# A change to a kernel

A Trainium2 kernel in raw Bass. Each change is traced through the code before it is run; then its result is given, and at the end why.

## The inputs

From the reference program:

~~~python
kernel_name = 'mk_lm_tower_d1_tok_ids1024_r4_f4419e'
~~~

The reference program's inputs, by name, type and shape:

~~~text
x: int32 [64, 128]
L0_tok_emb: float32 [8000, 256]
L0_tok_Wq: float32 [256, 256]
L0_tok_bq: float32 [256]
L0_tok_Wk: float32 [256, 256]
L0_tok_bk: float32 [256]
L0_tok_Wv: float32 [256, 256]
L0_tok_bv: float32 [256]
L0_tok_Wo: float32 [256, 256]
L0_tok_bo: float32 [256]
L0_attn_B_w: float32 [64, 256]
L0_attn_C_w: float32 [256, 64]
L0_attn_gate_w: float32 [256, 256]
L0_attn_gate_b: float32 [256]
L0_attn_log_decay: float32 [256]
L0_ffn_weight: float32 [256, 256]
~~~

## The kernel

This version passes the check below. Parts that the changes do not touch are left out, as marked.

~~~python
from contextlib import ExitStack
import concourse.bass as bass
from concourse import mybir
fp32 = mybir.dt.float32
f32r = mybir.dt.float32r
i32 = mybir.dt.int32
ALU = mybir.AluOpType
ACT = mybir.ActivationFunctionType
AX = mybir.AxisListType
BATCH, SEQ = 64, 128
VOCAB, D = 8000, 256
HEADS = 16
HD = D // HEADS
STATE = 64
P = 128
C = D // P
PAIRS = BATCH // 2
STEPS = 8
HPS = 4
HP = HEADS // 2
VW = 32
EPS = 1e-5
SCALE = HD ** -0.5
def build(nc, x, emb, wqT, bq, wkT, bk, wvT, bv, woT, bo, b_w, c_wT, gate_wT, gate_b, log_decay, ffn_wT, out):
    ctx = ExitStack()
    with ctx:
        def sb(name, shape, dt=fp32):
            return ctx.enter_context(nc.sbuf_tensor(name, shape, dt))
        def bank(name):
            return ctx.enter_context(nc.psum_tensor(name, [P, 512], fp32))
        def sem(name):
            return ctx.enter_context(nc.semaphore(name))
        ident = sb("ident", [P, P])
        ones = sb("ones", [P, SEQ])
        neg_half = sb("neg_half", [P, 2])
        raw = [sb(f"raw{i}", [P, C, D]) for i in range(3)]
        wk, wq, wv, wg, wo, ws = ([sb(f"{n}{part}", [P, C, D], f32r) for part in "hl"]
                                  for n in ("wk", "wq", "wv", "wg", "wo", "ws"))
        wf_sign = sb("wf_sign", [P, C, D], f32r)
        bw_sb, cw_sb = sb("bw_sb", [STATE, D]), sb("cw_sb", [STATE, D])
        bq_raw, bk_col, gb_raw, ld_col = (sb(n, [P, C]) for n in ("bq_raw", "bk_col", "gb_raw", "ld_col"))
        bq_col, gb_col = sb("bq_col", [P, C]), sb("gb_col", [P, C])
        e_ld, e_ld1, decay = sb("e_ld", [P, C]), sb("e_ld1", [P, C]), sb("decay", [P, C])
        powers = sb("powers", [P, C, SEQ])
        bv_row, bo_row = sb("bv_row", [P, D]), sb("bo_row", [P, D])
        x_raw = sb("x_raw", [BATCH, SEQ], i32)
        x_wrap, x_sum, x_clip = (sb(n, [BATCH, SEQ]) for n in ("x_wrap", "x_sum", "x_clip"))
        tok_ids = sb("tok_ids", [P, BATCH], i32)
        id_col = [[sb(f"id_col{p}{b}", [P, 1], i32) for b in range(2)] for p in range(2)]
        x_emb = [[sb(f"x_emb{p}{b}", [P, D]) for b in range(2)] for p in range(2)]
        xT, ctxT, xn1T, xn2T = ([sb(f"{n}{part}", [P, C, 2, SEQ], f32r) for part in "hl"]
                                for n in ("xT", "ctxT", "xn1T", "xn2T"))
        k_high, k_low, q_high, q_low = (sb(n, [P, C, 2 * SEQ], f32r) for n in ("k_high", "k_low", "q_high", "q_low"))
        q_stack = [sb(f"q_stack{p}", [P, HP, 2 * SEQ], f32r) for p in range(2)]
# ... lines 55 to 62 left out
        h0 = [sb(f"h0{p}", [P, 2, D]) for p in range(2)]
        h1 = sb("h1", [P, 2, D])
        stats1, stats2 = sb("stats1", [P, 2, 6]), sb("stats2", [P, 2, 6])
        mv1, mv2 = sb("mv1", [P, 2, 2]), sb("mv2", [P, 2, 2])
        ve1, ve2 = sb("ve1", [P, 2]), sb("ve2", [P, 2])
        rs1, rs2 = sb("rs1", [P, 2]), sb("rs2", [P, 2])
        xn1, xn2 = sb("xn1", [P, 2, D]), sb("xn2", [P, 2, D])
        gate_tanh = sb("gate_tanh", [P, C, 2, SEQ])
        state_in = sb("state_in", [P, C, 2, SEQ])
        state = sb("state", [P, C, 2, SEQ])
        gated = sb("gated", [P, C, 2, SEQ])
        y = [sb(f"y{p}", [P, 2, D]) for p in range(2)]
        ps_s = [bank(f"ps_s{p}") for p in range(2)]
        ps_t = bank("ps_t")
        ps_c = bank("ps_c")
        g0, g1, g2, g3 = (bank(f"ps_g{i}") for i in range(4))
        stacked = [sem(f"stacked{p}") for p in range(2)]
# ... lines 80 to 82 left out
        w_loaded, small_loaded, x_loaded = sem("w_loaded"), sem("small_loaded"), sem("x_loaded")
        const_step, const_ready, ids_step, ids_fin = sem("const_step"), sem("const_ready"), sem("ids_step"), sem("ids_fin")
        ids_turned, ids_ready, wstate_mm, prep_step, prep_done = (sem("ids_turned"), sem("ids_ready"), sem("wstate_mm"),
                                                      sem("prep_step"), sem("prep_done"))
        exp_ld, act_prep = sem("exp_ld"), sem("act_prep")
        col_copied, rs1_done, rs2_done = sem("col_copied"), sem("rs1_done"), sem("rs2_done")
        gathered = [[sem(f"gathered{p}{b}") for b in range(2)] for p in range(2)]
        stored = [sem(f"stored{p}") for p in range(2)]
        pe_x, pe_k, pe_q, pe_v = sem("pe_x"), sem("pe_k"), sem("pe_q"), sem("pe_v")
        pe_scores, pe_pT, pe_pv = sem("pe_scores"), sem("pe_pT"), sem("pe_pv")
        pe_ctxrow, pe_ctxT, pe_o, pe_xn1T = sem("pe_ctxrow"), sem("pe_ctxT"), sem("pe_o"), sem("pe_xn1T")
        pe_gate, pe_state, pe_gated, pe_xn2T, pe_ffn = (sem("pe_gate"), sem("pe_state"), sem("pe_gated"),
                                                        sem("pe_xn2T"), sem("pe_ffn"))
        act_x, act_exp, act_pT, act_ctx = sem("act_x"), sem("act_exp"), sem("act_pT"), sem("act_ctx")
        act_ctxT, act_xn1T, act_tanh, act_xn2T = sem("act_ctxT"), sem("act_xn1T"), sem("act_tanh"), sem("act_xn2T")
        dve_max, dve_v, dve_inv, dve_ctx = (sem("dve_max"), sem("dve_v"), sem("dve_inv"),
                                                     sem("dve_ctx"))
        dve_h0, dve_st1, dve_mv1, dve_ve1, dve_xn1 = (sem("dve_h0"), sem("dve_st1"), sem("dve_mv1"), sem("dve_ve1"),
                                                      sem("dve_xn1"))
        dve_h1, dve_st2, dve_mv2, dve_ve2, dve_xn2 = (sem("dve_h1"), sem("dve_st2"), sem("dve_mv2"), sem("dve_ve2"),
                                                      sem("dve_xn2"))
        act_khi, act_qhi = sem("act_khi"), sem("act_qhi")
        dve_ctxlo = sem("dve_ctxlo")
        dve_klo, dve_qlo, dve_xlo, dve_xn1lo, dve_xn2lo = (sem("dve_klo"), sem("dve_qlo"), sem("dve_xlo"),
                                                           sem("dve_xn1lo"), sem("dve_xn2lo"))
        dve_in, dve_scan, dve_gated, dve_y = sem("dve_in"), sem("dve_scan"), sem("dve_gated"), sem("dve_y")
        block = ctx.enter_context(nc.Block())
        def exists(pair):
            return not isinstance(pair, int) or 0 <= pair < PAIRS
        def await_event(eng, semaphore, per, pair, nth):
            if exists(pair):
                eng.wait_ge(semaphore, pair * per + nth)
        def await_dma(eng, semaphore, pair, par):
            if exists(pair):
                eng.wait_ge(semaphore, pair * 8 + (16 - 8 * par))
        def await_stack(eng, pair, par):
            if exists(pair):
                eng.wait_ge(stacked[par], pair * 96 + (192 - 96 * par))
        def turns(eng, turn):
            for t in range(-2, 6):
                turn(t, t % 2)
            with eng.Fori(3, PAIRS // 2 - 1) as body:
                turn(body * 2, 0)
                turn(body * 2 + 1, 1)
            for t in range(PAIRS - 2, PAIRS + 4):
                turn(t, t % 2)
        def before(t, s, back):
            return (t, s - back) if s >= back else (t - 1, s - back + STEPS)
        @block.sync
        def _(sp):
            sp.dma_start(x_raw[:], x).then_inc(x_loaded, 16)
            chunked = [w.rearrange("(c p) o -> p c o", p=P)
                       for w in (wkT, wqT, wvT, gate_wT, ffn_wT, woT)]
            for i in range(3):
                sp.dma_start(raw[i][:], chunked[i]).then_inc(raw_loaded[i], 16)
            sp.dma_start(bw_sb[:], b_w).then_inc(w_loaded, 16)
            sp.dma_start(cw_sb[:], c_wT).then_inc(w_loaded, 16)
            for i in range(3):
                sp.wait_ge(w_low, i + 1)
                sp.dma_start(raw[i][:], chunked[3 + i]).then_inc(raw_loaded[i], 16)
            def turn(t, par):
                if exists(t - 4):
                    await_event(sp, dve_y, 1, t - 4, 1)
                    dst = out.rearrange("(n b) p d -> n p b d", b=2)[t - 4]
                    sp.dma_start(dst, y[par][:]).then_inc(stored[par], 16)
                if exists(t + 1):
                    nxt = 1 - par
                    if isinstance(t, int) and t < 1:
                        sp.wait_ge(zeroed, 2 * t + 4)
                    await_event(sp, pe_scores, STEPS, t - 1, STEPS)
                    for half_done, src, rows in ((act_khi, k_high, (0, HD)), (dve_klo, k_low, (2 * HD,))):
                        await_event(sp, half_done, C, t + 1, C)
                        for a in range(2):
                            for row in rows:
                                at = slice(64 * a + row, 64 * a + row + HD)
                                sp.dma_start(k_stack[nxt][at, :, a].bitcast(fp32),
                                             src[64 * a:64 * a + 64].bitcast(fp32)).then_inc(stacked[nxt], 16)
                    for half_done, src, rows in ((act_qhi, q_high, (0, 2 * HD)), (dve_qlo, q_low, (HD,))):
                        await_event(sp, half_done, C, t + 1, C)
                        for a in range(2):
                            for row in rows:
                                at = slice(64 * a + row, 64 * a + row + HD)
                                sp.dma_start(q_stack[nxt][at].bitcast(fp32),
                                             src[64 * a:64 * a + 64].bitcast(fp32)).then_inc(stacked[nxt], 16)
            turns(sp, turn)
            for par in range(2):
                sp.wait_ge(stored[par], 16 * (PAIRS // 2))
        @block.gpsimd
        def _(pool):
            nc.gpsimd.memset(ident[:], 0.0).then_inc(const_step, 1)
            pool.wait_ge(const_step, 1)
            nc.gpsimd.affine_select(out=ident[:], in_=ident[:], compare_op=ALU.not_equal, fill=1.0, base=0,
                                    pattern=[[-1, P]], channel_multiplier=1).then_inc(const_ready, 1)
            nc.gpsimd.memset(neg_half[:], -0.5).then_inc(const_step, 1)
            pool.wait_ge(const_step, 2)
            pool.wait_ge(ids_ready, 1)
            def copy_ids(pair, par):
                if not exists(pair):
                    return
                for b in range(2):
                    await_dma(pool, gathered[par][b], pair - 2, par)
                    nc.gpsimd.tensor_copy(id_col[par][b][:],
                                          tok_ids[:, bass.ds(pair * 2 + b, 1)]).then_inc(col_copied, 1)
                await_event(pool, col_copied, 2, pair, 2)
                await_event(pool, pe_x, 1, pair - 2, 1)
            def gather(pair, par):
                if not exists(pair):
                    return
                for b in range(2):
                    nc.gpsimd.indirect_dma_start(
                        x_emb[par][b][:], None, emb,
                        bass.IndirectOffsetOnAxis(ap=id_col[par][b][:], axis=0)).then_inc(gathered[par][b], 16)
            def turn(t, par):
                copy_ids(t + 2, par)
                if exists(t - 2):
                    await_event(pool, dve_ve1, 1, t - 2, 1)
                    await_event(pool, dve_xn1, 2, t - 3, 2)
                    nc.gpsimd.tensor_tensor(rs1[:], ve1[:], neg_half[:], ALU.pow).then_inc(rs1_done, 1)
                gather(t + 2, par)
                if exists(t - 3):
                    await_event(pool, dve_ve2, 1, t - 3, 1)
                    await_event(pool, dve_xn2, 2, t - 4, 2)
                    nc.gpsimd.tensor_tensor(rs2[:], ve2[:], neg_half[:], ALU.pow).then_inc(rs2_done, 1)
                if isinstance(t, int) and t < 0:
                    nc.gpsimd.memset(k_stack[par][:].bitcast(fp32), 0.0).then_inc(zeroed, 1)
                    nc.gpsimd.memset(q_stack[par][:].bitcast(fp32), 0.0).then_inc(zeroed, 1)
            turns(pool, turn)
        @block.scalar
        def _(act):
            for n, (dst, src) in enumerate(((bq_raw, bq), (bk_col, bk), (gb_raw, gate_b), (ld_col, log_decay))):
                act.dma_start(dst[:], src).then_inc(small_loaded, 16)
            act.dma_start(bv_row[:], bv.partition_broadcast(P)).then_inc(small_loaded, 16)
            act.dma_start(bo_row[:], bo.partition_broadcast(P)).then_inc(small_loaded, 16)
            act.wait_ge(small_loaded, 96)
            nc.scalar.activation(e_ld[:], ld_col[:], ACT.Exp, scale=-1.0).then_inc(exp_ld, 1)
            nc.scalar.mul(bq_col[:], bq_raw[:], SCALE).then_inc(act_prep, 1)
            nc.scalar.mul(gb_col[:], gb_raw[:], 0.5).then_inc(act_prep, 1)
            act.wait_ge(act_prep, 2)
            def high_part(dst, src):
                nc.scalar.copy(dst[:], src[:]).then_inc(w_high, 1)
            for i, w in enumerate((wk, wq, wv)):
                act.wait_ge(raw_loaded[i], 16)
# ... lines 225 to 234 left out
            def turn(t, par):
                def exponentials(s):
                    if exists(t):
                        await_event(act, dve_max, STEPS, t, s + 1)
                        p2, s2 = before(t, s, 2)
                        await_event(act, pe_pT, STEPS, p2, s2 + 1)
                        for j in range(HPS):
                            last = nc.scalar.activation(probs[s % 2][:, j], ps_s[s % 2][:, j * SEQ:j * SEQ + SEQ],
                                                        ACT.Exp, bias=neg_max[s % 2][:, j:j + 1])
                        last.then_inc(act_exp, 1)
                def move_probsT(s):
                    pair, st = before(t, s, 2)
                    if exists(pair):
                        await_event(act, pe_pT, STEPS, pair, st + 1)
                        await_event(act, pe_pv, STEPS, *after_two(pair, st))
                        nc.scalar.copy(probsT[st % 2][:], ps_t[:]).then_inc(act_pT, 1)
                def after_two(pair, st):
                    p2, s2 = before(pair, st, 2)
                    return p2, s2 + 1
                def move_ctx(pair, b):
                    if exists(pair):
                        await_event(act, pe_pv, STEPS, pair, 4 * b + 4)
                        await_event(act, pe_ctxrow, 2, pair - 1, b + 1)
                        nc.scalar.copy(ctx_raw[b][:], ps_c[:]).then_inc(act_ctx, 1)
                def move_block(pair, dst, src, filled, freed, done):
                    if exists(pair):
                        await_event(act, filled, 1, pair, 1)
                        await_event(act, freed, 1, pair - 1, 1)
                        nc.scalar.copy(dst[:], src[:]).then_inc(done, 1)
# ... lines 264 to 295 left out
                if exists(t - 2):
                    await_event(act, pe_gate, 1, t - 2, 1)
                    await_event(act, dve_gated, 1, t - 3, 1)
                    for c in range(C):
                        nc.scalar.activation(gate_tanh[:, c], g1[:, c * 256:c * 256 + 256], ACT.Tanh,
                                             bias=gb_col[:, c:c + 1], scale=0.5).then_inc(act_tanh, 1)
                move_probsT(7)
                move_block(t - 3, xn2T[0], g3, pe_xn2T, pe_ffn, act_xn2T)
                exponentials(7)
            turns(act, turn)
        @block.vector
        def _(dve):
            nc.vector.memset(ones[:], 1.0).then_inc(prep_step, 1)
            nc.vector.memset(powers[:, :, 0:1], 0.5).then_inc(prep_step, 1)
            nc.vector.memset(state[:, :, :, 0:1], 0.0).then_inc(prep_step, 1)
            for par in range(2):
                nc.vector.memset(v_aug[par][:], 0.0).then_inc(prep_step, 1)
            dve.wait_ge(prep_step, 5)
            for par in range(2):
                nc.vector.memset(v_aug[par][:, :, :, HD:HD + 1], 1.0).then_inc(prep_step, 1)
            dve.wait_ge(x_loaded, 16)
            nc.vector.tensor_scalar(x_wrap[:], x_raw[:], 0.0, float(VOCAB), ALU.is_lt, ALU.mult).then_inc(ids_step, 1)
# ... lines 318 to 323 left out
            def low_part(part, src, n):
                dve.wait_ge(w_high, n)
                nc.vector.tensor_tensor(part[1][:], src, part[0][:].bitcast(fp32), ALU.subtract).then_inc(w_low, 1)
# ... lines 327 to 334 left out
            dve.wait_ge(raw_loaded[1], 32)
            dve.wait_ge(w_low, 4)
            nc.vector.tensor_scalar(raw[0][:], raw[1][:], 0.0, None, ALU.is_lt).then_inc(prep_step, 1)
            dve.wait_ge(prep_step, 8)
            nc.vector.scalar_tensor_tensor(wf_sign[:], raw[1][:], 0.0, raw[0][:], ALU.is_gt,
                                           ALU.subtract).then_inc(prep_done, 1)
            dve.wait_ge(exp_ld, 1)
            nc.vector.tensor_scalar(e_ld1[:], e_ld[:], 1.0, None, ALU.add).then_inc(prep_step, 1)
            dve.wait_ge(prep_step, 9)
            nc.vector.reciprocal(decay[:], e_ld1[:]).then_inc(prep_step, 1)
            dve.wait_ge(prep_step, 10)
            for c in range(C):
                nc.vector.tensor_tensor_scan(powers[:, c, 1:SEQ], decay[:, c:c + 1].to_broadcast([P, SEQ - 1]),
                                             state[:, 0, 0, 0:1].to_broadcast([P, SEQ - 1]), powers[:, c, 0:1],
                                             ALU.mult, ALU.add).then_inc(prep_step, 1)
            dve.wait_ge(prep_step, 12)
            dve.wait_ge(small_loaded, 96)
            def turn(t, par):
                def maxima(s):
                    if exists(t):
                        await_event(dve, pe_scores, STEPS, t, s + 1)
                        p2, s2 = before(t, s, 2)
                        await_event(dve, act_exp, STEPS, p2, s2 + 1)
                        nc.vector.tensor_reduce(neg_max[s % 2][:], ps_s[s % 2][:].rearrange("p (h k) -> p h k", h=HPS),
                                                axis=AX.X, op=ALU.max, negate=True).then_inc(dve_max, 1)
                def low_features(pair, parts, block, high_done, freed, done):
                    if exists(pair):
                        await_event(dve, high_done, 1, pair, 1)
                        await_event(dve, freed, 1, pair - 1, 1)
                        nc.vector.tensor_tensor(parts[1][:].rearrange("p c b s -> p (c b s)"), block[:],
                                                parts[0][:].rearrange("p c b s -> p (c b s)").bitcast(fp32),
                                                ALU.subtract).then_inc(done, 1)
                def norm_stats(pair, h, done_h, stats, done_st):
                    await_event(dve, done_h, 1, pair, 1)
                    for b in range(2):
                        nc.vector.bn_stats(stats[:, b], h[:, b]).then_inc(done_st, 1)
                def await_stats(pair, done_st, used):
                    await_event(dve, used, 2, pair - 1, 2)
                    await_event(dve, done_st, 2, pair, 2)
                def norm_moments(stats, mv, ve, done_mv, done_ve, pair):
                    for b in range(2):
                        nc.vector.bn_aggr(mv[:, b], stats[:, b]).then_inc(done_mv, 1)
                    await_event(dve, done_mv, 2, pair, 2)
                    nc.vector.tensor_scalar(ve[:], mv[:, :, 1], EPS, None, ALU.add).then_inc(done_ve, 1)
                def norm_apply(pair, h, mv, rs, xn, rs_done, freed, done):
                    await_event(dve, rs_done, 1, pair, 1)
                    await_event(dve, freed, 1, pair - 1, 1)
                    for b in range(2):
                        nc.vector.tensor_scalar(xn[:, b], h[:, b], mv[:, b, 0:1], rs[:, b:b + 1],
                                                ALU.subtract, ALU.mult).then_inc(done, 1)
                def context_norm(b, block):
                    if exists(t - 1):
                        r = block[:].rearrange("p (h w) -> p h w", w=VW)
                        await_event(dve, pe_ctxrow, 2, t - 1, b + 1)
                        nc.vector.reciprocal(inv_sum[:, b], r[:, :, HD]).then_inc(dve_inv, 1)
                        await_event(dve, dve_inv, 2, t - 1, b + 1)
                        await_event(dve, pe_ctxT, 1, t - 2, 1)
                        nc.vector.tensor_tensor(ctx_tok[:, b].rearrange("p (h w) -> p h w", w=HD), r[:, :, 0:HD],
                                                inv_sum[:, b].unsqueeze(2).to_broadcast([P, HEADS, HD]),
                                                ALU.mult).then_inc(dve_ctx, 1)
                def split_low(low, block, bias, high, high_done, done):
                    await_event(dve, high_done, C, t + 1, C)
                    await_stack(dve, t, par)
                    for c in range(C):
                        nc.vector.scalar_tensor_tensor(low[:, c], block[:, c * 256:c * 256 + 256], bias[:, c:c + 1],
                                                       high[:, c].bitcast(fp32), ALU.add,
                                                       ALU.subtract).then_inc(done, 1)
                maxima(0)
                if exists(t - 2):
                    await_event(dve, pe_o, 1, t - 2, 1)
                    nc.vector.tensor_tensor(h0[par][:], g2[:].rearrange("p (b d) -> p b d", b=2),
                                            bo_row[:].unsqueeze(1).to_broadcast([P, 2, D]),
                                            ALU.add).then_inc(dve_h0, 1)
                    norm_stats(t - 2, h0[par], dve_h0, stats1, dve_st1)
                if exists(t - 3):
                    for c in range(C):
                        for b in range(2):
                            await_event(dve, dve_in, 1, t - 3, 1)
                            nc.vector.tensor_tensor_scan(state[:, c, b, 1:SEQ], ones[:, 0:SEQ - 1],
                                                         state_in[:, c, b, 0:SEQ - 1], 0.0,
                                                         ALU.mult, ALU.add).then_inc(dve_scan, 1)
                    await_event(dve, dve_scan, 4, t - 3, 4)
                    await_event(dve, act_tanh, 2, t - 3, 2)
                    await_event(dve, pe_gated, 1, t - 4, 1)
                    nc.vector.scalar_tensor_tensor(gated[:], gate_tanh[:], 1.0, state[:], ALU.add,
                                                   ALU.mult).then_inc(dve_gated, 1)
                if exists(t - 4):
                    await_event(dve, pe_ffn, 1, t - 4, 1)
                    await_dma(dve, stored[par], t - 6, par)
                    nc.vector.tensor_tensor(y[par][:].rearrange("p b d -> p (b d)"), g0[:],
# ... lines 425 to 441 left out
                if exists(t - 2):
                    norm_apply(t - 2, h0[par], mv1, rs1, xn1, rs1_done, pe_xn1T, dve_xn1)
                if exists(t - 3):
                    await_event(dve, pe_gated, 1, t - 3, 1)
                    await_event(dve, dve_y, 1, t - 4, 1)
                    nc.vector.tensor_tensor(h1[:].rearrange("p b d -> p (b d)"), g3[:],
                                            h0[1 - par][:].rearrange("p b d -> p (b d)"), ALU.add).then_inc(dve_h1, 1)
                maxima(3)
                if exists(t - 3):
                    norm_stats(t - 3, h1, dve_h1, stats2, dve_st2)
# ... lines 452 to 467 left out
                maxima(7)
                if exists(t - 2):
                    await_event(dve, pe_state, 1, t - 2, 1)
                    await_event(dve, dve_scan, 4, t - 3, 4)
                    nc.vector.tensor_tensor(state_in[:], g0[:].rearrange("p (c b k) -> p c b k", c=C, b=2),
                                            powers[:].unsqueeze(2).to_broadcast([P, C, 2, SEQ]),
                                            ALU.mult).then_inc(dve_in, 1)
                low_features(t - 3, xn2T, g3, act_xn2T, pe_ffn, dve_xn2lo)
            turns(dve, turn)
        @block.tensor
        def _(pe):
            def mm(dst, lhsT, rhs, first=True, last=True):
                return nc.tensor.matmul(dst, lhsT, rhs, start=first, stop=last)
# ... lines 481 to 487 left out
            pe.wait_ge(ids_ready, 1)
            pe.wait_ge(w_low, 6)
            pe.wait_ge(prep_done, 1)
            PARTS = ((0, 0), (0, 1), (1, 0))
            def feature_major(dst, weight, src, done):
                for c in range(C):
                    terms = [(k, w, x) for k in range(C) for w, x in PARTS]
                    for n, (k, w, x) in enumerate(terms):
                        last = mm(dst[:, c * 256:c * 256 + 256], weight[w][:, k, c * P:c * P + P],
                                  src[x][:, k].rearrange("p b s -> p (b s)"), n == 0, n == len(terms) - 1)
                last.then_inc(done, 1)
            def token_major(dst, weight, src, parts, done):
                for b in range(2):
                    terms = [(k, w, x) for k in range(C) for w, x in parts]
                    for n, (k, w, x) in enumerate(terms):
                        last = mm(dst[:, b * D:b * D + D], src[x][:, k, b], weight[w][:, k],
                                  n == 0, n == len(terms) - 1)
                last.then_inc(done, 1)
            def to_features(dst, src, done):
                for c in range(C):
                    for b in range(2):
                        at = (2 * c + b) * SEQ
                        last = nc.tensor.transpose(dst[:, at:at + SEQ], src(b)[:, c * P:c * P + P], ident[:])
                last.then_inc(done, 1)
            def turn(t, par):
                def scores(s):
                    if not exists(t):
                        return
                    b, g = divmod(s, 4)
                    if s == 0:
                        await_stack(pe, t, par)
                    for c in range(C):
                        last = mm(ps_s[s % 2][:, c * 256:c * 256 + 256], q_stack[par][:, 2 * g + c, b * SEQ:b * SEQ + SEQ],
                                  k_stack[par][:, 2 * g + c, :, b * SEQ:b * SEQ + SEQ])
                    last.then_inc(pe_scores, 1)
                def turn_probs(s):
                    pair, st = before(t, s, 2)
                    if not exists(pair):
                        return
                    await_event(pe, act_exp, STEPS, pair, st + 1)
                    p1, s1 = before(pair, st, 1)
                    await_event(pe, act_pT, STEPS, p1, s1 + 1)
                    for j in range(HPS):
                        last = nc.tensor.transpose(ps_t[:, j * SEQ:j * SEQ + SEQ], probs[st % 2][:, j], ident[:])
                    last.then_inc(pe_pT, 1)
# ... lines 533 to 548 left out
                def context_rows(b, dst):
                    await_event(pe, act_ctx, 2, t - 1, b + 1)
                    for g in range(4):
                        last = nc.tensor.transpose(dst[:, g * P:g * P + P], ctx_raw[b][:, g], ident[:])
                    last.then_inc(pe_ctxrow, 1)
                def await_first(*events):
                    for semaphore, per, pair, nth in events:
                        if exists(pair):
                            await_event(pe, semaphore, per, pair, nth)
                            return
                def attention(s):
                    turn_probs(s)
                    scores(s)
                    context(s)
# ... lines 563 to 565 left out
                    await_first((dve_in, 1, t - 3, 1), (dve_y, 1, t - 5, 1))
                    token_major(g0, [wf_sign], xn2T, [(0, 0), (0, 1)], pe_ffn)
                if exists(t - 1):
                    await_first((act_tanh, 2, t - 3, 2), (dve_klo, C, t, C))
                    context_rows(0, g1)
                attention(1)
                if exists(t):
                    await_first((dve_h0, 1, t - 2, 1), (dve_v, 1, t - 1, 1))
                    token_major(g2, wv, xT, PARTS, pe_v)
                attention(2)
                if exists(t + 1):
                    for b in range(2):
                        await_dma(pe, gathered[1 - par][b], t + 1, 1 - par)
                    await_first((dve_y, 1, t - 4, 1), (dve_in, 1, t - 3, 1), (dve_qlo, C, t, C))
                    to_features(g0, lambda b: x_emb[1 - par][b], pe_x)
                if exists(t - 3):
                    await_event(pe, dve_gated, 1, t - 3, 1)
                    for b in range(2):
                        for c in range(C):
                            at = (2 * b + c) * SEQ
                            last = nc.tensor.transpose(g3[:, at:at + SEQ], gated[:, c, b], ident[:])
                    last.then_inc(pe_gated, 1)
                attention(3)
                if exists(t - 1):
                    await_first((dve_v, 1, t, 1), (dve_h0, 1, t - 2, 1))
# ... lines 591 to 605 left out
                    to_features(g2, lambda b: ctx_tok[:, b], pe_ctxT)
                if exists(t - 2):
                    await_event(pe, dve_xn1lo, 1, t - 2, 1)
                    await_first((dve_klo, C, t + 1, C), (dve_ctx, 2, t - 1, 1), (act_tanh, 2, t - 3, 2))
                    feature_major(g1, wg, xn1T, pe_gate)
                attention(6)
                if exists(t - 2):
                    await_first((dve_qlo, C, t + 1, C), (dve_y, 1, t - 4, 1))
                    feature_major(g0, ws, xn1T, pe_state)
                if exists(t - 3):
                    await_event(pe, dve_xn2, 2, t - 3, 2)
                    to_features(g3, lambda b: xn2[:, b], pe_xn2T)
                attention(7)
# ... lines 619 to 622 left out
def kernel(x, L0_tok_emb, L0_tok_Wq, L0_tok_bq, L0_tok_Wk, L0_tok_bk, L0_tok_Wv, L0_tok_bv, L0_tok_Wo, L0_tok_bo,
# ... lines 624 to 627 left out
    def turned(w):
        return np.ascontiguousarray(np.asarray(w).T)
    def column(b):
        return turned(np.asarray(b).reshape(C, P))
    head = np.arange(HEADS).reshape(4, C, 2).transpose(1, 2, 0)
    order = (head[:, :, None, :] * HD + np.arange(HD)[None, None, :, None]).reshape(-1)
    arrays = {
        "x": x, "emb": L0_tok_emb,
        "wqT": turned(np.asarray(L0_tok_Wq)[order]), "bq": column(np.asarray(L0_tok_bq)[order]),
        "wkT": turned(np.asarray(L0_tok_Wk)[order]), "bk": column(np.asarray(L0_tok_bk)[order]),
        "wvT": turned(L0_tok_Wv), "bv": L0_tok_bv, "woT": turned(L0_tok_Wo), "bo": L0_tok_bo,
        "b_w": L0_attn_B_w, "c_wT": turned(L0_attn_C_w), "gate_wT": turned(L0_attn_gate_w),
        "gate_b": column(L0_attn_gate_b), "log_decay": column(L0_attn_log_decay), "ffn_wT": turned(L0_ffn_weight),
    }
    arrays = {f"in_{n}": np.ascontiguousarray(np.asarray(a)) for n, a in arrays.items()}
    nc = bacc.Bacc("TRN2", target_bir_lowering=False, num_devices=1)
    args = [nc.dram_tensor(n, a.shape, mybir.dt.from_np(a.dtype), kind="ExternalInput").ap() for n, a in arrays.items()]
    out = nc.dram_tensor("out_0", (BATCH, SEQ, D), fp32, kind="ExternalOutput").ap()
# ... lines 646 to 649 left out
~~~

## The check

Each version is built for the chip and then run in the instruction-level simulator with its race detector on. The run must end, and the outputs must be finite and agree with the reference within bounds. A version can fail by a data race, a semaphore race, a deadlock, NaN or inf, wrong values, a read of memory that it has not written, or a refusal by the build. The simulator fills memory that was never written with NaN and refuses most reads of bytes that still belong to an earlier tile.

## Change 1, to the kernel above

~~~diff
--- before.py
+++ after.py
@@ -31,17 +31,21 @@
         def sem(name):
             return ctx.enter_context(nc.semaphore(name))
         ident = sb("ident", [P, P])
-        ones = sb("ones", [P, SEQ])
         neg_half = sb("neg_half", [P, 2])
         raw = [sb(f"raw{i}", [P, C, D]) for i in range(3)]
         wk, wq, wv, wg, wo, ws = ([sb(f"{n}{part}", [P, C, D], f32r) for part in "hl"]
                                   for n in ("wk", "wq", "wv", "wg", "wo", "ws"))
         wf_sign = sb("wf_sign", [P, C, D], f32r)
         bw_sb, cw_sb = sb("bw_sb", [STATE, D]), sb("cw_sb", [STATE, D])
-        bq_raw, bk_col, gb_raw, ld_col = (sb(n, [P, C]) for n in ("bq_raw", "bk_col", "gb_raw", "ld_col"))
-        bq_col, gb_col = sb("bq_col", [P, C]), sb("gb_col", [P, C])
+        bq_raw, bk_col, ld_col = (sb(n, [P, C]) for n in ("bq_raw", "bk_col", "ld_col"))
+        bq_col = sb("bq_col", [P, C])
         e_ld, e_ld1, decay = sb("e_ld", [P, C]), sb("e_ld1", [P, C]), sb("decay", [P, C])
         powers = sb("powers", [P, C, SEQ])
+        powers_tok = sb("powers_tok", [P, D])
+        earlier = sb("earlier", [P, SEQ])
+        gb_row, gb_high, gb_parts = sb("gb_row", [P, D]), sb("gb_high", [P, D], f32r), sb("gb_parts", [P, D], f32r)
+        one_of_each = sb("one_of_each", [P, SEQ], f32r)
+        zero_col = sb("zero_col", [P, 1])
         bv_row, bo_row = sb("bv_row", [P, D]), sb("bo_row", [P, D])
         x_raw = sb("x_raw", [BATCH, SEQ], i32)
         x_wrap, x_sum, x_clip = (sb(n, [BATCH, SEQ]) for n in ("x_wrap", "x_sum", "x_clip"))
@@ -67,10 +71,9 @@
         ve1, ve2 = sb("ve1", [P, 2]), sb("ve2", [P, 2])
         rs1, rs2 = sb("rs1", [P, 2]), sb("rs2", [P, 2])
         xn1, xn2 = sb("xn1", [P, 2, D]), sb("xn2", [P, 2, D])
-        gate_tanh = sb("gate_tanh", [P, C, 2, SEQ])
-        state_in = sb("state_in", [P, C, 2, SEQ])
-        state = sb("state", [P, C, 2, SEQ])
-        gated = sb("gated", [P, C, 2, SEQ])
+        gate_tanh = sb("gate_tanh", [P, 2, D])
+        state_in = sb("state_in", [P, 2, D])
+        gated = sb("gated", [P, 2, D])
         y = [sb(f"y{p}", [P, 2, D]) for p in range(2)]
         ps_s = [bank(f"ps_s{p}") for p in range(2)]
         ps_t = bank("ps_t")
@@ -84,14 +87,15 @@
         const_step, const_ready, ids_step, ids_fin = sem("const_step"), sem("const_ready"), sem("ids_step"), sem("ids_fin")
         ids_turned, ids_ready, wstate_mm, prep_step, prep_done = (sem("ids_turned"), sem("ids_ready"), sem("wstate_mm"),
                                                       sem("prep_step"), sem("prep_done"))
-        exp_ld, act_prep = sem("exp_ld"), sem("act_prep")
+        exp_ld, act_prep, powers_made, powers_turned = sem("exp_ld"), sem("act_prep"), sem("powers_made"), sem("powers_turned")
+        bias_made, bias_step = sem("bias_made"), sem("bias_step")
         col_copied, rs1_done, rs2_done = sem("col_copied"), sem("rs1_done"), sem("rs2_done")
         gathered = [[sem(f"gathered{p}{b}") for b in range(2)] for p in range(2)]
         stored = [sem(f"stored{p}") for p in range(2)]
         pe_x, pe_k, pe_q, pe_v = sem("pe_x"), sem("pe_k"), sem("pe_q"), sem("pe_v")
         pe_scores, pe_pT, pe_pv = sem("pe_scores"), sem("pe_pT"), sem("pe_pv")
         pe_ctxrow, pe_ctxT, pe_o, pe_xn1T = sem("pe_ctxrow"), sem("pe_ctxT"), sem("pe_o"), sem("pe_xn1T")
-        pe_gate, pe_state, pe_gated, pe_xn2T, pe_ffn = (sem("pe_gate"), sem("pe_state"), sem("pe_gated"),
+        pe_gate, pe_state, pe_sums, pe_xn2T, pe_ffn = (sem("pe_gate"), sem("pe_state"), sem("pe_sums"),
                                                         sem("pe_xn2T"), sem("pe_ffn"))
         act_x, act_exp, act_pT, act_ctx = sem("act_x"), sem("act_exp"), sem("act_pT"), sem("act_ctx")
         act_ctxT, act_xn1T, act_tanh, act_xn2T = sem("act_ctxT"), sem("act_xn1T"), sem("act_tanh"), sem("act_xn2T")
@@ -105,7 +109,7 @@
         dve_ctxlo = sem("dve_ctxlo")
         dve_klo, dve_qlo, dve_xlo, dve_xn1lo, dve_xn2lo = (sem("dve_klo"), sem("dve_qlo"), sem("dve_xlo"),
                                                            sem("dve_xn1lo"), sem("dve_xn2lo"))
-        dve_in, dve_scan, dve_gated, dve_y = sem("dve_in"), sem("dve_scan"), sem("dve_gated"), sem("dve_y")
+        dve_in, dve_gated, dve_y = sem("dve_in"), sem("dve_gated"), sem("dve_y")
         block = ctx.enter_context(nc.Block())
         def exists(pair):
             return not isinstance(pair, int) or 0 <= pair < PAIRS
@@ -117,7 +121,7 @@
                 eng.wait_ge(semaphore, pair * 8 + (16 - 8 * par))
         def await_stack(eng, pair, par):
             if exists(pair):
-                eng.wait_ge(stacked[par], pair * 96 + (192 - 96 * par))
+                eng.wait_ge(stacked[par], pair * 72 + (144 - 72 * par))
         def turns(eng, turn):
             for t in range(-2, 6):
                 turn(t, t % 2)
@@ -150,20 +154,18 @@
                     if isinstance(t, int) and t < 1:
                         sp.wait_ge(zeroed, 2 * t + 4)
                     await_event(sp, pe_scores, STEPS, t - 1, STEPS)
-                    for half_done, src, rows in ((act_khi, k_high, (0, HD)), (dve_klo, k_low, (2 * HD,))):
+                    for half_done, src, rows in ((act_khi, k_high, (0, 1)), (dve_klo, k_low, (2,))):
                         await_event(sp, half_done, C, t + 1, C)
                         for a in range(2):
                             for row in rows:
-                                at = slice(64 * a + row, 64 * a + row + HD)
+                                at = slice(64 * a + row, 64 * a + 64, 4)
                                 sp.dma_start(k_stack[nxt][at, :, a].bitcast(fp32),
                                              src[64 * a:64 * a + 64].bitcast(fp32)).then_inc(stacked[nxt], 16)
-                    for half_done, src, rows in ((act_qhi, q_high, (0, 2 * HD)), (dve_qlo, q_low, (HD,))):
+                    for half_done, src, rows in ((act_qhi, q_high, (0, 2)), (dve_qlo, q_low, (1,))):
                         await_event(sp, half_done, C, t + 1, C)
-                        for a in range(2):
-                            for row in rows:
-                                at = slice(64 * a + row, 64 * a + row + HD)
-                                sp.dma_start(q_stack[nxt][at].bitcast(fp32),
-                                             src[64 * a:64 * a + 64].bitcast(fp32)).then_inc(stacked[nxt], 16)
+                        for row in rows:
+                            sp.dma_start(q_stack[nxt][row:P:4].bitcast(fp32),
+                                         src[:].bitcast(fp32)).then_inc(stacked[nxt], 16)
             turns(sp, turn)
             for par in range(2):
                 sp.wait_ge(stored[par], 16 * (PAIRS // 2))
@@ -174,6 +176,10 @@
             nc.gpsimd.affine_select(out=ident[:], in_=ident[:], compare_op=ALU.not_equal, fill=1.0, base=0,
                                     pattern=[[-1, P]], channel_multiplier=1).then_inc(const_ready, 1)
             nc.gpsimd.memset(neg_half[:], -0.5).then_inc(const_step, 1)
+            nc.gpsimd.memset(earlier[:], 1.0).then_inc(bias_made, 1)
+            pool.wait_ge(bias_made, 1)
+            nc.gpsimd.affine_select(out=earlier[:], in_=earlier[:], compare_op=ALU.is_ge, fill=0.0, base=-1,
+                                    pattern=[[1, SEQ]], channel_multiplier=-1).then_inc(bias_made, 1)
             pool.wait_ge(const_step, 2)
             pool.wait_ge(ids_ready, 1)
             def copy_ids(pair, par):
@@ -209,15 +215,17 @@
             turns(pool, turn)
         @block.scalar
         def _(act):
-            for n, (dst, src) in enumerate(((bq_raw, bq), (bk_col, bk), (gb_raw, gate_b), (ld_col, log_decay))):
+            for n, (dst, src) in enumerate(((bq_raw, bq), (bk_col, bk), (ld_col, log_decay))):
                 act.dma_start(dst[:], src).then_inc(small_loaded, 16)
             act.dma_start(bv_row[:], bv.partition_broadcast(P)).then_inc(small_loaded, 16)
             act.dma_start(bo_row[:], bo.partition_broadcast(P)).then_inc(small_loaded, 16)
+            act.dma_start(gb_row[:], gate_b.partition_broadcast(P)).then_inc(small_loaded, 16)
             act.wait_ge(small_loaded, 96)
             nc.scalar.activation(e_ld[:], ld_col[:], ACT.Exp, scale=-1.0).then_inc(exp_ld, 1)
             nc.scalar.mul(bq_col[:], bq_raw[:], SCALE).then_inc(act_prep, 1)
-            nc.scalar.mul(gb_col[:], gb_raw[:], 0.5).then_inc(act_prep, 1)
-            act.wait_ge(act_prep, 2)
+            nc.scalar.copy(gb_high[:], gb_row[:]).then_inc(act_prep, 1)
+            nc.scalar.copy(gb_parts[0:64], gb_row[0:64]).then_inc(act_prep, 1)
+            act.wait_ge(act_prep, 3)
             def high_part(dst, src):
                 nc.scalar.copy(dst[:], src[:]).then_inc(w_high, 1)
             for i, w in enumerate((wk, wq, wv)):
@@ -296,21 +304,19 @@
                 if exists(t - 2):
                     await_event(act, pe_gate, 1, t - 2, 1)
                     await_event(act, dve_gated, 1, t - 3, 1)
-                    for c in range(C):
-                        nc.scalar.activation(gate_tanh[:, c], g1[:, c * 256:c * 256 + 256], ACT.Tanh,
-                                             bias=gb_col[:, c:c + 1], scale=0.5).then_inc(act_tanh, 1)
+                    nc.scalar.activation(gate_tanh[:], g1[:].rearrange("p (b d) -> p b d", b=2), ACT.Tanh,
+                                         scale=0.5).then_inc(act_tanh, 1)
                 move_probsT(7)
                 move_block(t - 3, xn2T[0], g3, pe_xn2T, pe_ffn, act_xn2T)
                 exponentials(7)
             turns(act, turn)
         @block.vector
         def _(dve):
-            nc.vector.memset(ones[:], 1.0).then_inc(prep_step, 1)
             nc.vector.memset(powers[:, :, 0:1], 0.5).then_inc(prep_step, 1)
-            nc.vector.memset(state[:, :, :, 0:1], 0.0).then_inc(prep_step, 1)
+            nc.vector.memset(zero_col[:], 0.0).then_inc(prep_step, 1)
             for par in range(2):
                 nc.vector.memset(v_aug[par][:], 0.0).then_inc(prep_step, 1)
-            dve.wait_ge(prep_step, 5)
+            dve.wait_ge(prep_step, 4)
             for par in range(2):
                 nc.vector.memset(v_aug[par][:, :, :, HD:HD + 1], 1.0).then_inc(prep_step, 1)
             dve.wait_ge(x_loaded, 16)
@@ -335,20 +341,29 @@
             dve.wait_ge(raw_loaded[1], 32)
             dve.wait_ge(w_low, 4)
             nc.vector.tensor_scalar(raw[0][:], raw[1][:], 0.0, None, ALU.is_lt).then_inc(prep_step, 1)
-            dve.wait_ge(prep_step, 8)
+            dve.wait_ge(prep_step, 7)
             nc.vector.scalar_tensor_tensor(wf_sign[:], raw[1][:], 0.0, raw[0][:], ALU.is_gt,
                                            ALU.subtract).then_inc(prep_done, 1)
             dve.wait_ge(exp_ld, 1)
             nc.vector.tensor_scalar(e_ld1[:], e_ld[:], 1.0, None, ALU.add).then_inc(prep_step, 1)
+            dve.wait_ge(prep_step, 8)
+            nc.vector.reciprocal(decay[:], e_ld1[:]).then_inc(prep_step, 1)
             dve.wait_ge(prep_step, 9)
-            nc.vector.reciprocal(decay[:], e_ld1[:]).then_inc(prep_step, 1)
-            dve.wait_ge(prep_step, 10)
             for c in range(C):
                 nc.vector.tensor_tensor_scan(powers[:, c, 1:SEQ], decay[:, c:c + 1].to_broadcast([P, SEQ - 1]),
-                                             state[:, 0, 0, 0:1].to_broadcast([P, SEQ - 1]), powers[:, c, 0:1],
-                                             ALU.mult, ALU.add).then_inc(prep_step, 1)
-            dve.wait_ge(prep_step, 12)
+                                             zero_col[:].to_broadcast([P, SEQ - 1]), powers[:, c, 0:1],
+                                             ALU.mult, ALU.add).then_inc(powers_made, 1)
             dve.wait_ge(small_loaded, 96)
+            dve.wait_ge(act_prep, 2)
+            nc.vector.memset(one_of_each[:].bitcast(fp32), 0.0).then_inc(bias_step, 1)
+            dve.wait_ge(bias_step, 1)
+            for row in (0, 64):
+                nc.vector.memset(one_of_each[row:row + 1].bitcast(fp32), 1.0).then_inc(bias_step, 1)
+            nc.vector.tensor_tensor(gb_parts[64:P], gb_row[64:P], gb_high[64:P].bitcast(fp32),
+                                    ALU.subtract).then_inc(bias_step, 1)
+            dve.wait_ge(powers_turned, 1)
+            nc.vector.tensor_copy(powers_tok[:], ps_t[:, 0:D]).then_inc(powers_made, 1)
+            dve.wait_ge(powers_made, 3)
             def turn(t, par):
                 def maxima(s):
                     if exists(t):
@@ -406,18 +421,6 @@
                                             bo_row[:].unsqueeze(1).to_broadcast([P, 2, D]),
                                             ALU.add).then_inc(dve_h0, 1)
                     norm_stats(t - 2, h0[par], dve_h0, stats1, dve_st1)
-                if exists(t - 3):
-                    for c in range(C):
-                        for b in range(2):
-                            await_event(dve, dve_in, 1, t - 3, 1)
-                            nc.vector.tensor_tensor_scan(state[:, c, b, 1:SEQ], ones[:, 0:SEQ - 1],
-                                                         state_in[:, c, b, 0:SEQ - 1], 0.0,
-                                                         ALU.mult, ALU.add).then_inc(dve_scan, 1)
-                    await_event(dve, dve_scan, 4, t - 3, 4)
-                    await_event(dve, act_tanh, 2, t - 3, 2)
-                    await_event(dve, pe_gated, 1, t - 4, 1)
-                    nc.vector.scalar_tensor_tensor(gated[:], gate_tanh[:], 1.0, state[:], ALU.add,
-                                                   ALU.mult).then_inc(dve_gated, 1)
                 if exists(t - 4):
                     await_event(dve, pe_ffn, 1, t - 4, 1)
                     await_dma(dve, stored[par], t - 6, par)
@@ -442,10 +445,14 @@
                 if exists(t - 2):
                     norm_apply(t - 2, h0[par], mv1, rs1, xn1, rs1_done, pe_xn1T, dve_xn1)
                 if exists(t - 3):
-                    await_event(dve, pe_gated, 1, t - 3, 1)
+                    await_event(dve, pe_sums, 1, t - 3, 1)
+                    await_event(dve, act_tanh, 1, t - 3, 1)
+                    nc.vector.scalar_tensor_tensor(gated[:], gate_tanh[:], 1.0,
+                                                   g3[:].rearrange("p (b d) -> p b d", b=2), ALU.add,
+                                                   ALU.mult).then_inc(dve_gated, 1)
+                    await_event(dve, dve_gated, 1, t - 3, 1)
                     await_event(dve, dve_y, 1, t - 4, 1)
-                    nc.vector.tensor_tensor(h1[:].rearrange("p b d -> p (b d)"), g3[:],
-                                            h0[1 - par][:].rearrange("p b d -> p (b d)"), ALU.add).then_inc(dve_h1, 1)
+                    nc.vector.tensor_tensor(h1[:], gated[:], h0[1 - par][:], ALU.add).then_inc(dve_h1, 1)
                 maxima(3)
                 if exists(t - 3):
                     norm_stats(t - 3, h1, dve_h1, stats2, dve_st2)
@@ -468,9 +475,9 @@
                 maxima(7)
                 if exists(t - 2):
                     await_event(dve, pe_state, 1, t - 2, 1)
-                    await_event(dve, dve_scan, 4, t - 3, 4)
-                    nc.vector.tensor_tensor(state_in[:], g0[:].rearrange("p (c b k) -> p c b k", c=C, b=2),
-                                            powers[:].unsqueeze(2).to_broadcast([P, C, 2, SEQ]),
+                    await_event(dve, pe_sums, 1, t - 3, 1)
+                    nc.vector.tensor_tensor(state_in[:], g0[:].rearrange("p (b d) -> p b d", b=2),
+                                            powers_tok[:].unsqueeze(1).to_broadcast([P, 2, D]),
                                             ALU.mult).then_inc(dve_in, 1)
                 low_features(t - 3, xn2T, g3, act_xn2T, pe_ffn, dve_xn2lo)
             turns(dve, turn)
@@ -488,6 +495,14 @@
             pe.wait_ge(ids_ready, 1)
             pe.wait_ge(w_low, 6)
             pe.wait_ge(prep_done, 1)
+            pe.wait_ge(powers_made, 2)
+            for c in range(C):
+                last = nc.tensor.transpose(ps_t[:, c * P:c * P + P], powers[:, c], ident[:])
+            last.then_inc(powers_turned, 1)
+            pe.wait_ge(powers_made, 3)
+            pe.wait_ge(bias_made, 2)
+            pe.wait_ge(bias_step, 4)
+            pe.wait_ge(act_prep, 3)
             PARTS = ((0, 0), (0, 1), (1, 0))
             def feature_major(dst, weight, src, done):
                 for c in range(C):
@@ -496,12 +511,14 @@
                         last = mm(dst[:, c * 256:c * 256 + 256], weight[w][:, k, c * P:c * P + P],
                                   src[x][:, k].rearrange("p b s -> p (b s)"), n == 0, n == len(terms) - 1)
                 last.then_inc(done, 1)
-            def token_major(dst, weight, src, parts, done):
+            def token_major(dst, weight, src, parts, done, bias=None):
                 for b in range(2):
-                    terms = [(k, w, x) for k in range(C) for w, x in parts]
-                    for n, (k, w, x) in enumerate(terms):
-                        last = mm(dst[:, b * D:b * D + D], src[x][:, k, b], weight[w][:, k],
-                                  n == 0, n == len(terms) - 1)
+                    at = dst[:, b * D:b * D + D]
+                    terms = [(src[x][:, k, b], weight[w][:, k]) for k in range(C) for w, x in parts]
+                    if bias is not None:
+                        terms.append((one_of_each[:], bias[:]))
+                    for n, (tokens, columns) in enumerate(terms):
+                        last = mm(at, tokens, columns, n == 0, n == len(terms) - 1)
                 last.then_inc(done, 1)
             def to_features(dst, src, done):
                 for c in range(C):
@@ -566,25 +583,21 @@
                     await_first((dve_in, 1, t - 3, 1), (dve_y, 1, t - 5, 1))
                     token_major(g0, [wf_sign], xn2T, [(0, 0), (0, 1)], pe_ffn)
                 if exists(t - 1):
-                    await_first((act_tanh, 2, t - 3, 2), (dve_klo, C, t, C))
+                    await_first((act_tanh, 1, t - 3, 1), (dve_klo, C, t, C))
                     context_rows(0, g1)
                 attention(1)
                 if exists(t):
                     await_first((dve_h0, 1, t - 2, 1), (dve_v, 1, t - 1, 1))
                     token_major(g2, wv, xT, PARTS, pe_v)
                 attention(2)
+                if exists(t - 3):
+                    await_event(pe, dve_in, 1, t - 3, 1)
+                    mm(g3[:], earlier[:], state_in[:].rearrange("p b d -> p (b d)")).then_inc(pe_sums, 1)
                 if exists(t + 1):
                     for b in range(2):
                         await_dma(pe, gathered[1 - par][b], t + 1, 1 - par)
                     await_first((dve_y, 1, t - 4, 1), (dve_in, 1, t - 3, 1), (dve_qlo, C, t, C))
                     to_features(g0, lambda b: x_emb[1 - par][b], pe_x)
-                if exists(t - 3):
-                    await_event(pe, dve_gated, 1, t - 3, 1)
-                    for b in range(2):
-                        for c in range(C):
-                            at = (2 * b + c) * SEQ
-                            last = nc.tensor.transpose(g3[:, at:at + SEQ], gated[:, c, b], ident[:])
-                    last.then_inc(pe_gated, 1)
                 attention(3)
                 if exists(t - 1):
                     await_first((dve_v, 1, t, 1), (dve_h0, 1, t - 2, 1))
@@ -606,12 +619,12 @@
                     to_features(g2, lambda b: ctx_tok[:, b], pe_ctxT)
                 if exists(t - 2):
                     await_event(pe, dve_xn1lo, 1, t - 2, 1)
-                    await_first((dve_klo, C, t + 1, C), (dve_ctx, 2, t - 1, 1), (act_tanh, 2, t - 3, 2))
-                    feature_major(g1, wg, xn1T, pe_gate)
+                    await_first((dve_klo, C, t + 1, C), (dve_ctx, 2, t - 1, 1), (act_tanh, 1, t - 3, 1))
+                    token_major(g1, wg, xn1T, PARTS, pe_gate, gb_parts)
                 attention(6)
                 if exists(t - 2):
                     await_first((dve_qlo, C, t + 1, C), (dve_y, 1, t - 4, 1))
-                    feature_major(g0, ws, xn1T, pe_state)
+                    token_major(g0, ws, xn1T, PARTS, pe_state)
                 if exists(t - 3):
                     await_event(pe, dve_xn2, 2, t - 3, 2)
                     to_features(g3, lambda b: xn2[:, b], pe_xn2T)
@@ -637,7 +650,7 @@
         "wkT": turned(np.asarray(L0_tok_Wk)[order]), "bk": column(np.asarray(L0_tok_bk)[order]),
         "wvT": turned(L0_tok_Wv), "bv": L0_tok_bv, "woT": turned(L0_tok_Wo), "bo": L0_tok_bo,
         "b_w": L0_attn_B_w, "c_wT": turned(L0_attn_C_w), "gate_wT": turned(L0_attn_gate_w),
-        "gate_b": column(L0_attn_gate_b), "log_decay": column(L0_attn_log_decay), "ffn_wT": turned(L0_ffn_weight),
+        "gate_b": L0_attn_gate_b, "log_decay": column(L0_attn_log_decay), "ffn_wT": turned(L0_ffn_weight),
     }
     arrays = {f"in_{n}": np.ascontiguousarray(np.asarray(a)) for n, a in arrays.items()}
     nc = bacc.Bacc("TRN2", target_bir_lowering=False, num_devices=1)
~~~

### Trace

1. The hunks, in order.
- Buffers: `ones`, `gb_raw`, `gb_col` and `state` go. `powers_tok`, `earlier`, `gb_row`, `gb_high`, `gb_parts`, `one_of_each` and `zero_col` come. `gate_tanh`, `state_in` and `gated` become [P, 2, D].
- Semaphores: `powers_made`, `powers_turned`, `bias_made`, `bias_step` and `pe_sums` come; `pe_gated` and `dve_scan` go.
- `await_stack` uses 72/144. The SP copies go to partitions with step 4, and q uses one copy per row.
- Pool builds `earlier`. ACT loads the gate bias and makes its high part. Tanh is one instruction.
- DVE prep is recounted. Scan and old gating go; the new gating reads g3.
- PE turns `powers` through ps_t, adds a bias term, makes gate and state token-major, and forms the sums in g3.
- The host passes `gate_b` flat.

2. Stack counts. K issues 2 halves × 3 rows = 6 copies, q issues 3, so one pair adds 9 × 16 = 144. The wait is `pair * 72 + (144 - 72 * par)`: pair 0 gives 144, pair 1 gives 144 on the other semaphore, pair 2 gives 288, pair 31 gives 2232 + 72 = 2304 = 16 × 144. Each is the full total, so no partial DMA count is trusted.

3. Do the stepped copies put values in the right rows? K source `src[64a:64a+64]` is [64, 2, 256]; destination `slice(64 * a + row, 64 * a + 64, 4)` is 16 partitions, [16, 8, 256]. Both hold 32768 elements. Flat order sends source partition 4i+g, chunk c to destination i, slot 2g+c, as `order` with its (c, a, hd, g) arrangement wants. For q, `[row:P:4]` is 32 partitions and the source is 128; i = 16 is partition 64+row and takes source 64..67. The halves therefore stay in place. Row phases: k holds high, high, low, zero; q holds high, low, high, zero. The products are hh, hl, lh, as before. The step is in dim 0, where the Trainium skill's DMA page puts the partition. Phase 3 is never copied and stays at the Pool memset of zero.

4. DVE prep counts. powers, zero_col and two v_aug give 4; two columns of ones give 6; `is_lt` gives 7, then `wait 7`; e_ld1 gives 8; reciprocal gives 9. All waits agree. The scans read `zero_col` and `powers[...,0:1]`, covered by the wait for 4. The lines left out between these hold no increment in the old total of 12, so none in the new.

5. `powers_made`: two scans, then the copy. PE waits 2, and the third increment needs `powers_turned`, so 2 means both scans. PE writes ps_t[:, 0:256], DVE copies it, PE waits 3 before the first `turn_probs`. Layout: transpose of `powers[:, c]` gives [token, feature] at c*P, which is the D order. Could an earlier prep use of ps_t collide? PE has waited `ids_ready`, `w_low` 6 and `prep_done`; the prep PSUM lines are left out, but those waits cover the readers of ids and weights.

6. Bias. `small_loaded`: bq, bk, ld, bv, bo, gb = 6 × 16 = 96. ACT increments `act_prep` for bq_col, gb_high and gb_parts[0:64]; the skill calls ACT's queue strict FIFO, so 2 covers gb_high. DVE reads gb_high[64:P] after `wait_ge(act_prep, 2)` and writes gb_parts[64:P]. PE waits act_prep 3 and bias_step 4 = 1 + 2 + 1. Rows 0 and 64 of `one_of_each` are 1 after the full memset is waited on. The product is high + low, each once. All 128 rows of gb_parts are written. Tanh of 0.5*(x+b) equals the old form.

7. `earlier`: value −1 − p + i ≥ 0 keeps 1 for i > p, else 0. As lhsT it gives sum over p < i, the exclusive sum, with row 0 zero like the old `state[..., 0:1]`. Both operands are fp32, output 512 columns, one bank. PE waits bias_made 2.

8. Does the sums matmul overwrite g3 early? In turn t it waits dve_in of t-3, issued by DVE in turn t-1 before `low_features(t - 3, xn2T, g3, ...)`, so dve_in alone does not cover that read of pair t-4. The `pe_ffn` matmul of pair t-4, issued earlier in turn t, consumes both parts of xn2T, so its operands need dve_xn2lo, which itself follows act_xn2T. That wait would sit in the three lines left out before it. For t = 3 no xn2T exists; the earlier g3 content for xn1T was read before `await_event(pe, dve_xn1lo, 1, t - 2, 1)` in turn 2. On the printed evidence the bank is free.

9. The next g3 writer is xn1T of t-2, in lines left out; the old code had to await h1, the g3 reader. Now h1 comes after `await_event(dve, dve_gated, ...)`, so dve_h1 still implies the g3 read is finished.

10. Other reuse. state_in of t-2 is overwritten after `pe_sums` of t-3. gate_tanh is overwritten after `dve_gated` of t-3. gated is overwritten one turn after h1, and `norm_stats` waited dve_h1. h1 awaits dve_y of t-4. g0: the next ffn or x transpose waits dve_in. Each instruction has at most one PSUM tensor input.

11. Counts and deadlock. Printed act_tanh waits all became `1, ..., 1`. At turn 3, PE issues scores 0..2 and then sums, needing dve_in of pair 0 from turn 2. DVE after its earlier work waits pe_sums and act_tanh of pair 0 (turn 2), then gates. PE goes on to attention 3 without needing the gate. ACT tanh in turn 3 needs dve_gated of pair 0, before maxima(3). No cycle. Turn 34 handles pair 31 the same way, with `exists(t - 3)` on PE and DVE.

12. Token-major layout: g1 and g0 hold (b d). The `weight[w][:, k]` rhs is [P, 256] and the lhsT is [P, SEQ]. powers_tok broadcasts over b, and h1 adds (b d) to h0. The two halves of a bank are closed groups in turn, so the `first_mm` clear costs nothing.

13. SBUF grows by about 2.5 KiB, which is small. The `bitcast(fp32)` memset into an f32r tensor has the form used on k_stack.

14. Forecast: no fault shows in the printed lines. The riskiest access is the sums matmul into g3, closed by the low-part wait that the preceding `pe_ffn` operands need; the stepped copies are closed by the matching flat order. A pass is expected.

Verdict before the run: it passes the check (chance of passing: 86 in 100).

### Result

The version passed the check. It also gave the right result on a Trainium2 chip.

## Why change 1 passed

A near version deadlocked:

~~~text
DeadlockException: Deadlock detected!
simulate(): machine quiescent with 24 timeline(s) still parked — deadlock:
  core 0 I-1707: parked on SemWait { wait: SyncWait { sync_type: semaphore, id: 151, ant_name: Some("act_x"), wait_mode: sem_ge_imm, wait_value: Some(1), wait_reg: None }, receive_overhead_ns: 7 }
  core 0 I-2795: parked on SemWait { wait: SyncWait { sync_type: semaphore, id: 124, ant_name: Some("bias_made"), wait_mode: sem_ge_imm, wait_value: Some(2), wait_reg: None }, receive_overhead_ns: 12 }
[cut]
~~~

From that version to this one:

~~~diff
--- before.py
+++ after.py
@@ -177,4 +177,8 @@
                                     pattern=[[-1, P]], channel_multiplier=1).then_inc(const_ready, 1)
             nc.gpsimd.memset(neg_half[:], -0.5).then_inc(const_step, 1)
+            nc.gpsimd.memset(earlier[:], 1.0).then_inc(bias_made, 1)
+            pool.wait_ge(bias_made, 1)
+            nc.gpsimd.affine_select(out=earlier[:], in_=earlier[:], compare_op=ALU.is_ge, fill=0.0, base=-1,
+                                    pattern=[[1, SEQ]], channel_multiplier=-1).then_inc(bias_made, 1)
             pool.wait_ge(const_step, 2)
             pool.wait_ge(ids_ready, 1)
~~~

The change adds a new constant, `earlier`, and PE stops at `pe.wait_ge(bias_made, 2)` before its first turn. It could most easily break if that count had no producers. Pool supplies both. `nc.gpsimd.memset(earlier[:], 1.0).then_inc(bias_made, 1)` gives 1. Pool then waits for that 1, and the `affine_select` on `earlier` gives 2. These lines stand before `pool.wait_ge(ids_ready, 1)`, so they need nothing from PE.

The near version lacks exactly these four lines, and no other printed line increments `bias_made`. Its message shows I-2795 parked on `bias_made` with `wait_value: Some(2)`: the PE wait can never be met. I-1707, parked on `act_x` at 1, is likely a follower, since PE never reaches the transposes that raise `pe_x`.

The same lines are also the only writers of `earlier`, which the sums matmul reads as lhsT. A near version without the PE wait as well is not run. The deciding rule comes from the code and the message: each wait needs enough reachable increments.

The trace in hindsight. Step 7 decides most: it works out the mask and says "PE waits bias_made 2", but it does not count the two Pool increments or the Pool wait on 1 between them. Step 11 looks for cycles only inside the turns, so the prep wait that hung the near version was closed only in part. Step 13 recounts well: 5124 bytes added less 2576 removed is 2548 per partition. Steps 5, 8 and 9 rest on left-out lines: the earlier use of ps_t, the wait before the `pe_ffn` matmul, and the next g3 writer. The pass, with the right result on the chip, shows no failure from those places in the run made.

To carry over. When a change adds a constant built on one engine and a semaphore wait for it on another, count each increment that can meet the wait and check that its producer is reached without anything that the waiter issues after that wait.
